# A change to a kernel

A Trainium2 kernel in raw Bass. Each change is traced through the code before it is run; then its result is given, and at the end why.

## The inputs

The reference program's inputs, by name, type and shape:

~~~text
x: float32 [16, 128, 128]
ctx_1024: float32 [16, 128, 128]
L0_attn_Wq: float32 [128, 128]
L0_attn_bq: float32 [128]
L0_attn_Wk: float32 [128, 128]
L0_attn_bk: float32 [128]
L0_attn_Wv: float32 [128, 128]
L0_attn_bv: float32 [128]
L0_attn_Wo: float32 [128, 128]
L0_attn_bo: float32 [128]
L0_xattn_Wq: float32 [128, 128]
L0_xattn_Wk: float32 [128, 128]
L0_xattn_Wv: float32 [128, 128]
L0_xattn_bv: float32 [128]
L0_xattn_Wo: float32 [128, 128]
L0_xattn_bo: float32 [128]
L0_ffn_router_w1: float32 [128, 128]
L0_ffn_router_w2: float32 [128, 16]
L0_ffn_w1: float32 [16, 128, 256]
L0_ffn_w2: float32 [16, 128, 256]
L0_ffn_w3: float32 [16, 256, 128]
~~~

## The kernel

This version passes the check below. Parts that the changes do not touch are left out, as marked.

~~~python
import numpy as np
import concourse.bass as bass
from concourse import mybir
from contextlib import ExitStack
B, S, D = 16, 128, 128
H, HD = 16, 8
E, CAP, F = 16, 32, 256
HT = 4
NG = B // HT
MT = F // 128
EPS = 1e-5
SCALE = HD ** -0.5
MASKED = -1e30
RSQRT_MAGIC = 1597463007
NEWTON = 3
LOW_BITS = 12
C_ID, C_IOTA = 0, 128
C_END = C_IOTA + CAP
WQ, WK, WV, WO, XQ, XK, XV, XO, RW1 = range(9)
BV, BO, XBV, XBO = range(4)
def constants():
    c = np.zeros((128, C_END), np.float32)
    c[:, C_ID:C_ID + 128] = np.eye(128)
    p = np.arange(128)
    c[:, C_IOTA:C_IOTA + CAP] = np.arange(1, CAP + 1)
    own = np.zeros((128, HT), np.float32)
    own[p, (p // HD) % HT] = 1.0
    q, k = p[:, None], p[None, :]
    causal = np.where(k <= q, 0.0, MASKED)
    strict = np.where((k < q) | ((q == 0) & (k == 0)), 0.0, MASKED)
    return np.concatenate([c, own], 1), np.stack([np.eye(128), causal, strict], 1).astype(np.float32)
def decoder_kernel(nc, x, ctx_t, consts, masks, weights, bias_cols, bias_rows, rw2, expert_w, scratch, out):
    f32, f32r, bf16, i32 = mybir.dt.float32, mybir.dt.float32r, mybir.dt.bfloat16, mybir.dt.int32
    ALU, ACT, AX = mybir.AluOpType, mybir.ActivationFunctionType, mybir.AxisListType
    ctx = ExitStack()
    with ctx:
        def sb(name, shape, dt=f32):
            return ctx.enter_context(nc.sbuf_tensor(name, shape, dt))
        def ps(name, shape):
            return ctx.enter_context(nc.psum_tensor(name, shape, f32))
        def sem(name):
            return ctx.enter_context(nc.semaphore(name))
        resid = sb("resid", [128, B, 128])
        kv = sb("kv", [128, 4 * B * 128])
        q_parts = kv[:, 0:1024].rearrange("p (s t) -> p s t", s=2)
        k_parts = kv[:, 1024:2048].rearrange("p (s t) -> p s t", s=2)
# ... lines 47 to 53 left out
        maskf = sb("maskf", [128, 3, 128])
        ident = cst[:, C_ID:C_ID + 128]
        iota = cst[:, C_IOTA:C_IOTA + CAP]
        own = cst[:, C_END:C_END + HT]
        ident_b = sb("ident_b", [128, 128], bf16)
        mask_b = [sb(f"mask_b{i}", [128, HT, 128], bf16) for i in range(2)]
        wt = sb("wt", [128, 9, 128])
        wo_own = [sb(f"wo_own{i}", [128, HT, 128]) for i in range(2)]
        bcol = sb("bcol", [128, 2])
        bq_scaled = sb("bq_scaled", [128, 1])
        brow = sb("brow", [128, 4, 128])
        table_in = sb("table_in", [128, 1])
        table_out = sb("table_out", [128, 4])
        rw2p = sb("rw2p", [128, 32])
        keys_bd = [sb(f"keys_bd{r}", [128, 4, HT, 128], f32r) for r in range(2)]
        values = [sb(f"values{r}", [128, 128]) for r in range(2)]
        probs = [work[:, 4096 + 1024 * u:5120 + 1024 * u].rearrange("p (h k) -> p h k", h=8) for u in (0, 1)]
        probs_t = [work[:, 6144 + 512 * i:6656 + 512 * i] for i in range(4)]
        neg_max = [sb(f"neg_max{u}", [128, 8]) for u in range(2)]
        sums = [sb(f"sums{r}", [128, H]) for r in range(2)]
        rec_small = sb("rec_small", [128, H])
        rec = [sb(f"rec{r}", [128, HT, 4, 32]) for r in range(2)]
        rec_t = [sb(f"rec_t{r}", [128, HT, 128]) for r in range(2)]
        heads = [sb(f"heads{r}", [128, HT, 128]) for r in range(2)]
        bn6 = sb("bn6", [128, B, 6])
        mv = sb("mv", [128, B, 2])
        var = sb("var", [128, B])
        rs = sb("rs", [128, B])
        tmp = sb("tmp", [128, B])
        rsi = sb("rsi", [128, B], i32)
        normed4 = sb("normed4", [128, HT, 128])
        normed4_t = sb("normed4_t", [128, HT, 128])
        ctx4 = sb("ctx4", [128, HT, 128])
        lneg = sb("lneg", [128, NG])
        zsum = sb("zsum", [128, NG])
        top = sb("top", [128, NG, CAP])
        tsum = sb("tsum", [128, NG])
        ones = sb("ones", [128, NG, 128])
        def by_group(area, i):
            return area[:, 512 * i:512 * i + 512].rearrange("p (g t) -> p g t", g=NG)
        norm_t = [by_group(kv, g) for g in range(NG)]
        hid = [by_group(kv, NG + g) for g in range(NG)]
        probs_e, left, picked = [by_group(kv, 2 * NG + i) for i in range(3)]
        norm = work[:, 0:2048].rearrange("p (b d) -> p b d", b=B)
        place = [by_group(work, 4 + i) for i in range(2)]
        place_t = [by_group(work, 6 + i) for i in range(2)]
        sel = [sb(f"sel{r}", [128, E, CAP]) for r in range(3)]
        selw = [sb(f"selw{r}", [128, E, CAP]) for r in range(2)]
        scatter = late[:, :].rearrange("p (b m t) -> p b m t", b=B, m=4)
        exp_in = kv[:, :].rearrange("p (e b c) -> p e b c", e=E, b=B)
# ... lines 104 to 112 left out
        score_p = ps("score_p", [128, 4, HT, 128])
        turn_p = [ps(f"turn_p{i}", [128, HT, 128]) for i in range(2)]
        heads_p = ps("heads_p", [128, HT, 128])
        aux_p = ps("aux_p", [128, HT, 128])
        banks = [score_p[:, i] for i in range(4)] + [turn_p[0][:], turn_p[1][:], heads_p[:], aux_p[:]]
# ... lines 118 to 132 left out
        s_split = sem("s_split")
        s_q_written = sem("s_q_written")
        s_k_written = sem("s_k_written")
# ... lines 136 to 144 left out
        s_rec = sem("s_rec")
        s_rec_turned = sem("s_rec_turned")
        s_rec_copied = sem("s_rec_copied")
        s_turned = sem("s_turned")
        s_turn_copied = sem("s_turn_copied")
        s_turn3_copied = sem("s_turn3_copied")
        s_mixed = sem("s_mixed")
        s_heads = sem("s_heads")
        s_projected = sem("s_projected")
        s_added = sem("s_added")
        s_norm = sem("s_norm")
        s_norm_t = sem("s_norm_t")
        s_norm_tc = sem("s_norm_tc")
        s_hid = sem("s_hid")
        s_hid_s = sem("s_hid_s")
        s_logits = sem("s_logits")
        s_lmax = sem("s_lmax")
        s_lexp = sem("s_lexp")
        s_place = sem("s_place")
        s_place_t = sem("s_place_t")
# ... lines 165 to 171 left out
        s_w = [sem(f"s_w{r}") for r in range(4)]
        s_gate = sem("s_gate")
        s_value = sem("s_value")
        s_silu = sem("s_silu")
        s_act = sem("s_act")
        s_y = sem("s_y")
        s_yc = sem("s_yc")
        s_yd = [sem(f"s_yd{r}") for r in range(2)]
        s_comb = sem("s_comb")
        s_fin = sem("s_fin")
        s_out = sem("s_out")
        COMBINE_BANKS = (6, 7, 0, 1, 2, 3, 4, 5)
        STACKED = 16 * 4
        CONSTS = 16 * 6
        block = ctx.enter_context(nc.Block())
        JOBS = 2 * B
        PREPS = JOBS // HT
        def at_least(n, least):
            return not isinstance(n, int) or n >= least
        def steps(engine, step, slot):
            step(0)
            with engine.Fori(1, 3) as k:
                step(k, SELF)
            step(3)
            step(4)
            with engine.Fori(5, 7) as k:
                step(k, CROSS)
            step(7)
            slot(JOBS, 0, PREPS)
            slot(JOBS + 1, 1, PREPS)
        SELF, CROSS = 0, 1
        KEYS, QUERIES, VALUES, TURN = range(4)
        def kind_of(n, kind):
            return kind if not isinstance(n, int) else SELF if n < B else CROSS
        def has_next(k):
            return not isinstance(k, int) or k < PREPS - 1
        def next_kind(k, kind):
            return kind if not isinstance(k, int) else SELF if k + 1 < NG else CROSS
        def batches_of(q, kind):
            return (q if kind == SELF else q - NG) * HT
        def batches_ahead(k, kind):
            return (k + 2) % NG * HT if isinstance(k, int) else ((2 if kind == SELF else 6) - k) * (B - HT)
        def parity(k, kind):
            return k % 2 if isinstance(k, int) else k * -1 + (2 if kind == SELF else 6)
        def next_parity(k, kind):
            return (k + 1) % 2 if isinstance(k, int) else k - (1 if kind == SELF else 5)
        def newton(vector, engine, cols):
            v, y, w = var[:, cols], rs[:, cols], tmp[:, cols]
            for i in range(NEWTON):
                if i > 0:
                    engine.drain()
                vector.tensor_tensor(w, y, y, ALU.mult)
                engine.drain()
                vector.tensor_tensor(w, w, v, ALU.mult)
                engine.drain()
                vector.tensor_scalar(w, w, -0.5, 1.5, ALU.mult, ALU.add)
                engine.drain()
                last = vector.tensor_tensor(y, y, w, ALU.mult)
            return last
        @block.sync
        def _(sp):
            for g in range(NG):
                sp.dma_start(resid[:, HT * g:HT * g + HT, :],
                             x[HT * g:HT * g + HT].rearrange("b s d -> s b d")).then_inc(s_x[g], 16)
                if g == 0:
                    sp.dma_start(cst[:], consts).then_inc(s_const, 16)
                    sp.dma_start(wt[:], weights).then_inc(s_const, 16)
                    sp.dma_start(maskf[:], masks).then_inc(s_const, 16)
                    sp.dma_start(bcol[:], bias_cols).then_inc(s_const, 16)
                    sp.dma_start(brow[:], bias_rows).then_inc(s_const, 16)
            sp.wait_ge(s_pool_const, 1)
            sp.dma_start(rw2p[:, 0:E], rw2).then_inc(s_const, 16)
            sp.dma_start(ctx_all, ctx_t).then_inc(s_ctx, 16)
            def stack(q, r):
                sp.wait_ge(s_split, q * 2 + 1)
                sp.dma_start(scratch[KEYS], k_parts).then_inc(s_k_written, 16)
                if at_least(q, 2):
                    sp.wait_ge(s_keys, q * 4 - 4)
                sp.wait_ge(s_k_written, q * 16 + 16)
                for s in range(4):
                    sp.dma_start(k_stack[32 * s:32 * s + 32, r].rearrange("p g b t -> p g (b t)"),
                                 scratch[KEYS, :, (0, 1, 0, 1)[s], :].rearrange("(g p) t -> p g t", g=4)).then_inc(s_k_stack, 16)
                sp.wait_ge(s_split, q * 2 + 2)
                sp.dma_start(scratch[QUERIES], q_parts).then_inc(s_q_written, 16)
                sp.wait_ge(s_q_written, q * 16 + 16)
                for b in range(HT):
                    if at_least(q, 1):
                        sp.wait_ge(s_scored, (q * 4 + b) * 2 - 6)
                    for s in range(4):
                        sp.dma_start(q_stack[b][32 * s:32 * s + 32],
                                     scratch[QUERIES, :, (0, 0, 1, 1)[s], 128 * b:128 * b + 128]
                                     .rearrange("(g p) t -> p g t", g=4)).then_inc(s_q_stack[b], 16)
            stack(0, 0)
            stack(1, 1)
            with sp.Fori(1, PREPS // 2) as q2:
                for r in range(2):
                    stack(q2 * 2 + r, r)
            def load(e, e4):
                sp.dma_start(ws[e4][:], expert_w[e]).then_inc(s_w[e4], 16)
            def spread(m, e4):
                sp.wait_ge(s_yc, m * 4 + e4 + 1)
                for b4 in range(HT):
                    dst = exp_out_g[CAP * e4:CAP * e4 + CAP, :, b4, m, :]
                    sp.dma_start(dst, y_s[e4 % 2][CAP * b4:CAP * b4 + CAP, :, :]).then_inc(s_yd[e4 % 2], 16)
            for e4 in range(4):
                load(e4, e4)
            with sp.Fori(0, E // 4 - 1) as m:
                for e4 in range(4):
                    sp.wait_ge(s_y, m * 4 + e4 + 1)
                    load(m * 4 + e4 + 4, e4)
                    spread(m, e4)
            for e4 in range(4):
                spread(E // 4 - 1, e4)
            for g in range(NG):
                sp.wait_ge(s_fin, NG + g + 1)
                sp.dma_start(out[HT * g:HT * g + HT].rearrange("b s d -> s b d"),
                             resid[:, HT * g:HT * g + HT, :]).then_inc(s_out, 16)
            sp.wait_ge(s_out, 16 * NG)
        @block.tensor
        def _(pe):
            pe.wait_ge(s_const, CONSTS)
            def piece(q, i, kind, bank):
# ... lines 294 to 300 left out
                elif i == QUERIES:
                    pe.wait_ge(s_n4c, q + 1)
                    nc.tensor.matmul(bank, wt[:, wq, :], normed4_t[:], start=True, stop=True).then_inc(s_qp, 1)
                elif i == KEYS:
                    if kind == CROSS:
                        pe.wait_ge(s_ctx4, q - NG + 1)
                    else:
                        pe.wait_ge(s_n4c, q + 1)
                    nc.tensor.matmul(bank, wt[:, wk, :], source[:], start=True, stop=True).then_inc(s_kp, 1)
                else:
                    for b in range(HT):
# ... lines 312 to 331 left out
            def turn(n, g):
                if g % 2 == 0:
                    pe.wait_ge(s_exped, n * 2 + g // 2 + 1)
                if g >= 2:
                    pe.wait_ge(s_turn_copied, n * 3 + g - 1)
                elif at_least(n, 1):
                    pe.wait_ge((s_turn_copied, s_turn3_copied)[g], (n * 3, n)[g])
                for j in range(HT):
                    last = nc.tensor.transpose(turn_p[g % 2][:, j, :], probs[g // 2][:, HT * (g % 2) + j, :], ident)
                last.then_inc(s_turned, 1)
            def mix(n, r, g):
                if g == 0:
                    pe.wait_ge(s_v, n + 1)
                    if at_least(n, 1):
                        pe.wait_ge(s_added, n)
                if g < 3:
                    pe.wait_ge(s_turn_copied, n * 3 + g + 1)
                else:
                    pe.wait_ge(s_turn3_copied, n + 1)
                rows = slice(32 * g, 32 * g + 32)
                last = nc.tensor.matmul(heads_p[rows], values[r][:, rows], probs_t[g], start=True, stop=True)
                if g == 3:
                    last.then_inc(s_mixed, 1)
            def turn_rec(n, r, b, k):
                pe.wait_ge(s_rec, n + 1)
                if b == 0 and not (isinstance(k, int) and k == PREPS):
                    pe.wait_ge(s_n4c, k + 2)
                elif not has_next(k):
                    pe.wait_ge(s_rec_copied, n)
                elif b == VALUES + 1:
                    pe.wait_ge(s_v_out, k + 2)
                else:
                    pe.wait_ge(s_qk_out, k * 2 + 2 + b)
                for j in range(HT):
                    last = nc.tensor.transpose(aux_p[:, j, :], rec[r][:, j].rearrange("p g w -> p (g w)"), ident)
                last.then_inc(s_rec_turned, 1)
            def project(n, r, kind):
                pe.wait_ge(s_heads, n + 1)
                for j in range(HT):
                    last = nc.tensor.matmul(heads_p[:, 0, :], heads[r][:, j, :], wo_own[kind][:, j, :],
                                            start=(j == 0), stop=(j == HT - 1))
                last.then_inc(s_projected, 1)
            def slot(n, b, k, kind=None):
                r = b % 2
                has, has1, has2 = not isinstance(n, int) or n < JOBS, at_least(n, 1) and (not isinstance(n, int) or n <= JOBS), at_least(n, 2)
                if has:
                    score(n, b, 0, kind_of(n, kind))
                if has2:
                    project(n - 2, r, kind_of(n - 2 if isinstance(n, int) else n, kind))
                if has1:
                    turn(n - 1, 0)
                    turn(n - 1, 1)
                    turn_rec(n - 1, 1 - r, b, k)
                if has:
                    score(n, b, 1, kind_of(n, kind))
                if has1:
                    mix(n - 1, 1 - r, 0)
                    mix(n - 1, 1 - r, 1)
                    turn(n - 1, 2)
                    turn(n - 1, 3)
                if has_next(k) and has:
                    if has1:
                        pe.wait_ge(s_rec_copied, n)
                    piece(k + 2 if b == TURN else k + 1, b, next_kind(k, kind), aux_p[:])
                if has1:
                    mix(n - 1, 1 - r, 2)
                    mix(n - 1, 1 - r, 3)
            def step(k, kind=None):
                for b in range(HT):
                    slot(k * HT + b, b, k, kind)
            steps(pe, step, slot)
            pe.wait_ge(s_rec_copied, JOBS)
            pe.wait_ge(s_turn3_copied, JOBS)
            nc.tensor.matmul(banks[4], wt[:, RW1, :], normed4_t[:], start=True, stop=True).then_inc(s_hid, 1)
            for g in range(1, NG):
                pe.wait_ge(s_norm, g)
                for b in range(HT):
                    last = nc.tensor.transpose(banks[g][:, b, :], norm[:, HT * g + b, :], ident)
                last.then_inc(s_norm_t, 1)
            for g in range(1, NG):
                pe.wait_ge(s_norm_tc, g)
                nc.tensor.matmul(banks[4 + g], wt[:, RW1, :], norm_t[g], start=True, stop=True).then_inc(s_hid, 1)
            for g in range(NG):
                pe.wait_ge(s_hid_s, g + 1)
                for b in range(HT):
                    last = nc.tensor.matmul(banks[0][32 * b:32 * b + 32, g, :], rw2p[:], hid[g][:, b, :],
                                            start=True, stop=True)
                last.then_inc(s_logits, 1)
            for i in range(2):
                pe.wait_ge(s_place, i + 1)
                for g in range(NG):
                    last = nc.tensor.transpose(banks[1 + i][:, g, :], place[i][:, g, :], ident)
                last.then_inc(s_place_t, 1)
            def gather(b):
                pe.wait_ge(s_sel, b + 1)
                if b >= 2:
                    pe.wait_ge(s_gat_copied, b - 1)
                nc.tensor.matmul(banks[4 + b % 2], norm[:, b, :], sel[b % 3][:], start=True, stop=True).then_inc(s_gathered, 1)
            gather(0)
            for b in range(B):
                if b < B - 1:
# ... lines 433 to 436 left out
                for m in range(4):
                    last = nc.tensor.transpose(banks[6 + b % 2][:, m, :], selw[b % 2][:, 4 * m:4 * m + 4, :], ident)
                last.then_inc(s_scat, 1)
            def gate_value(e, e4):
                pe.wait_ge(s_w[e4], (e - e4) * 4 + 16)
                for m in range(MT):
                    if not (isinstance(e, int) and e == 0):
                        pe.wait_ge(s_act, e * MT + m - 1)
                    cols = slice(128 * m, 128 * m + 128)
                    nc.tensor.matmul(banks[m], w1s[e4][:, cols], exp_in[:, e], start=True, stop=True).then_inc(s_gate, 1)
                    nc.tensor.matmul(banks[2 + m], w2s[e4][:, cols], exp_in[:, e], start=True, stop=True).then_inc(s_value, 1)
            def outputs(e, e4):
                r = e4 % 2
                pe.wait_ge(s_act, e * MT + MT)
                if not (isinstance(e, int) and e < 2):
                    pe.wait_ge(s_yc, e - 1)
                for g in range(NG):
                    for m in range(MT):
                        last = nc.tensor.matmul(banks[4 + r][:, g, :], act_s[r][:, m, 128 * g:128 * g + 128],
                                                w3s[e4][:, m, :], start=(m == 0), stop=(m == MT - 1))
                last.then_inc(s_y, 1)
# ... lines 458 to 467 left out
            def combine(g, bank, ms):
                for b in range(HT):
                    for m in ms:
                        last = nc.tensor.matmul(banks[bank][:, b, :], scatter[:, HT * g + b, m, :], exp_out[:, HT * g + b, m, :],
                                                start=(m == ms[0]), stop=(m == ms[-1]))
                last.then_inc(s_comb, 1)
# ... lines 474 to 484 left out
        def _(act):
            def load_table(i, function):
                nc.scalar.activation(table_out[:, i:i + 1], table_in[:], function)
            act.wait_ge(s_pool_const, 1)
            load_table(0, ACT.Exp)
            act.wait_ge(s_const, CONSTS)
            def piece(q, i, kind, bank):
                if i == TURN:
                    act.wait_ge(s_n4t, q + 1)
                    if at_least(q, 1):
                        act.wait_ge(s_qp, q)
                        act.wait_ge(s_vp, q)
                    nc.scalar.copy(normed4_t[:], bank).then_inc(s_n4c, 1)
                elif i in (QUERIES, KEYS):
                    done, stacked = ((s_kp, [s_k_stack]), (s_qp, s_q_stack))[i]
                    act.wait_ge(done, q + 1)
                    if at_least(q, 1):
                        for stack in stacked:
                            act.wait_ge(stack, q * STACKED)
                    to, bank = (k_parts, q_parts)[i][:, 1, :], bank.rearrange("p b t -> p (b t)")
                    if kind == SELF:
                        last = nc.scalar.activation(to, bank, ACT.Identity, bias=(bcol[:, 1:2], bq_scaled[:])[i],
                                                    scale=(1.0, SCALE)[i])
                    else:
                        last = nc.scalar.activation(to, bank, ACT.Copy, scale=(1.0, SCALE)[i])
                    last.then_inc(s_qk_out, 1)
            piece(0, TURN, SELF, banks[0])
            act.wait_ge(s_dve_const, 1)
            piece(0, KEYS, SELF, banks[1])
            piece(0, QUERIES, SELF, banks[2])
            piece(1, TURN, SELF, aux_p[:])
            def exps(n, r, u):
                act.wait_ge(s_maxed, n * 2 + u + 1)
                if at_least(n, 1):
                    act.wait_ge(s_turned, n * 4 + 2 * u - 2)
                if at_least(n, 2) and u == 0:
                    act.wait_ge(s_rec, n - 1)
                for h in range(8):
                    last = nc.scalar.activation(probs[u][:, h, :], score_p[:, 2 * u + h // HT, h % HT, :], ACT.Exp,
                                                bias=neg_max[u][:, h:h + 1], accum_out=sums[r][:, 8 * u + h:8 * u + h + 1])
                last.then_inc(s_exped, 1)
            def slot(n, b, k, kind=None):
                has = not isinstance(n, int) or n < JOBS
                has1 = at_least(n, 1) and (not isinstance(n, int) or n <= JOBS)
                if has:
                    exps(n, b % 2, 0)
                if at_least(n, 1) and (not isinstance(n, int) or n <= JOBS):
                    act.wait_ge(s_rec_turned, n)
                    if at_least(n, 3):
                        act.wait_ge(s_heads, n - 2)
                    nc.scalar.copy(rec_t[1 - b % 2][:], aux_p[:]).then_inc(s_rec_copied, 1)
                if has1:
                    act.wait_ge(s_turned, n * 4)
                    nc.scalar.copy(probs_t[3], turn_p[1][:].rearrange("p a b -> p (a b)")).then_inc(s_turn3_copied, 1)
                if has:
                    exps(n, b % 2, 1)
                    if has_next(k) and b != VALUES:
                        piece(k + 2 if b == TURN else k + 1, b, next_kind(k, kind), aux_p[:])
            def step(k, kind=None):
                for b in range(HT):
                    slot(k * HT + b, b, k, kind)
            steps(act, step, slot)
            load_table(1, ACT.Silu)
            for g in range(1, NG):
                act.wait_ge(s_norm_t, g)
                nc.scalar.copy(norm_t[g], banks[g]).then_inc(s_norm_tc, 1)
            for g in range(NG):
                act.wait_ge(s_hid, g + 1)
                nc.scalar.activation(hid[g], banks[4 + g], ACT.Silu).then_inc(s_hid_s, 1)
            load_table(2, ACT.Exp)
            for g in range(NG):
                if g == 0:
                    act.wait_ge(s_lmax, 1)
                nc.scalar.activation(probs_e[:, g, :], banks[0][:, g, :], ACT.Exp, bias=lneg[:, g:g + 1],
                                     accum_out=zsum[:, g:g + 1]).then_inc(s_lexp, 1)
            load_table(3, ACT.Silu)
            act.wait_ge(s_place_t, 2)
            nc.scalar.copy(place_t[1], banks[2]).then_inc(s_place_c, 1)
            with act.Fori(0, B // 2) as b2:
                for r in range(2):
                    act.wait_ge(s_gathered, b2 * 2 + r + 1)
                    nc.scalar.copy(exp_in[:, :, b2 * 2 + r, :],
                                   banks[4 + r].rearrange("p a b -> p (a b)").rearrange("p (e c) -> p e c", e=E)
                                   ).then_inc(s_gat_copied, 1)
            def silu(e):
                for m in range(MT):
                    act.wait_ge(s_gate, e * MT + m + 1)
                    if not (isinstance(e, int) and e == 0):
                        act.wait_ge(s_act, e * MT + m - 1)
                    nc.scalar.activation(gate_s[m][:], banks[m], ACT.Silu).then_inc(s_silu, 1)
            def copy_out(e, e4):
                act.wait_ge(s_y, e + 1)
                if not (isinstance(e, int) and e < 2):
                    act.wait_ge(s_yd[e4 % 2], (e - e4) * 8 * HT + 16 * HT * (e4 // 2))
                nc.scalar.copy(y_s[e4 % 2][:], banks[4 + e4 % 2]).then_inc(s_yc, 1)
            silu(0)
            for e4 in range(3):
                silu(e4 + 1)
                copy_out(e4, e4)
            with act.Fori(1, E // 4) as m4:
                for e4 in range(4):
                    silu(m4 * 4 + e4)
                    if e4 == 0:
                        act.wait_ge(s_y, m4 * 4)
                        act.wait_ge(s_yd[1], m4 * 32 * HT - 16 * HT)
                        nc.scalar.copy(y_s[1][:], banks[5]).then_inc(s_yc, 1)
                    else:
                        copy_out(m4 * 4 + e4 - 1, e4 - 1)
            copy_out(E - 1, 3)
        @block.gpsimd
        def _(pool):
            nc.gpsimd.memset(table_in[:], 0.0)
            nc.gpsimd.memset(rw2p[:], 0.0).then_inc(s_pool_const, 1)
            nc.gpsimd.memset(ones[:, :, 1:128], 1.0)
            nc.gpsimd.memset(ones[:, :, 0:1], 0.0).then_inc(s_pool_const, 1)
            def add_bias(q, kind):
                pool.wait_ge(s_n4, q + 1)
                group = resid[:, bass.ds(batches_of(q, kind), HT), :]
                row = brow[:, BO if kind == SELF else XBO, :].unsqueeze(1).broadcast_to([128, HT, 128])
                nc.gpsimd.tensor_tensor(group, group, row, ALU.add).then_inc(s_biased, 1)
            def fetch_keys(n, r, b, stacked, ring):
                pool.wait_ge(s_k_stack, stacked * STACKED)
                if at_least(n, 2):
                    pool.wait_ge(s_scored, n * 2 - 2)
                nc.gpsimd.tensor_tensor(keys_bd[r][:], k_stack[:, ring, :, b, :].unsqueeze(2).broadcast_to([128, 4, HT, 128]),
                                        own.unsqueeze(1).unsqueeze(3).broadcast_to([128, 4, HT, 128]), ALU.mult
                                        ).then_inc(s_keys, 1)
            def fetch_values(n, r, kind, k):
                pool.wait_ge(s_v_out, k + 1)
                if at_least(n, 2):
                    pool.wait_ge(s_mixed, n - 1)
                nc.gpsimd.tensor_copy(values[r][:], vt[:, n if kind == SELF else n - B, :]).then_inc(s_v, 1)
            pool.wait_ge(s_const, CONSTS)
            fetch_keys(0, 0, 0, 1, 0)
            add_bias(0, SELF)
            def step(k, kind=None):
                for b in range(HT):
                    n = k * HT + b
                    fetch_values(n, b % 2, kind_of(n, kind), k)
                    if b == 0 and has_next(k) and next_kind(k, kind) == CROSS:
                        group = ctx_all[:, bass.ds(k + 1 - NG, 1), :]
                        pool.wait_ge(s_ctx, 16)
                        nc.gpsimd.tensor_copy(ctx4[:].rearrange("p b t -> p (b t)").unsqueeze(1), group).then_inc(s_ctx4, 1)
                    if b < 3:
                        fetch_keys(n + 1, (b + 1) % 2, b + 1, k + 1, parity(k, kind))
# ... lines 630 to 639 left out
            def no_slot(n, b, k):
                pass
            steps(pool, step, no_slot)
            pool.wait_ge(s_place_c, 1)
            for b in range(B):
# ... lines 645 to 648 left out
                nc.gpsimd.tensor_tensor(selw[b % 2][:], sel[b % 3][:], weight.unsqueeze(2).broadcast_to([128, E, CAP]),
                                        ALU.mult).then_inc(s_selw, 1)
        @block.vector
        def _(dve):
            def stats(first, col):
                for i in range(HT):
                    nc.vector.bn_stats(bn6[:, col + i, :], resid[:, first + i, :])
                dve.drain()
                for i in range(HT):
                    nc.vector.bn_aggr(mv[:, col + i, :], bn6[:, col + i, :])
            def first_guess(cols):
                v, i = var[:, cols], rsi[:, cols]
                dve.drain()
                nc.vector.tensor_scalar(v, mv[:, cols, 1], EPS, None, ALU.add)
                dve.drain()
                nc.vector.tensor_scalar(i, v.bitcast(i32), 1, None, ALU.logical_shift_right)
                dve.drain()
                return nc.vector.tensor_scalar(rs[:, cols].bitcast(i32), i, -1.0, float(RSQRT_MAGIC), ALU.mult, ALU.add)
            def rsqrt(cols):
                first_guess(cols)
                dve.drain()
                newton(nc.vector, dve, cols)
                dve.drain()
            def normalise(first, col, target=None, count=0):
                if not (isinstance(count, int) and count == 0):
                    dve.wait_ge(s_n4t, count)
                for b in range(HT):
                    last = nc.vector.tensor_scalar((normed4 if target is None else target)[:, b, :], resid[:, first + b, :], mv[:, bass.ds(col + b, 1), 0],
                                                   rs[:, bass.ds(col + b, 1)], ALU.subtract, ALU.mult)
                return last
# ... lines 679 to 686 left out
            for i, w in enumerate((WO, XO)):
                last = nc.vector.tensor_tensor(wo_own[i][:], wt[:, w, :].unsqueeze(1).broadcast_to([128, HT, 128]),
                                               own.unsqueeze(2).broadcast_to([128, HT, 128]), ALU.mult)
            nc.vector.tensor_scalar(bq_scaled[:], bcol[:, 0:1], SCALE, None, ALU.mult).then_inc(s_dve_const, 1)
            def values_out(q, kind, bank):
                dve.wait_ge(s_vp, q + 1)
                row = brow[:, BV if kind == SELF else XBV, :].unsqueeze(1).broadcast_to([128, HT, 128])
                nc.vector.tensor_tensor(vt[:, bass.ds(batches_of(q, kind), HT), :], bank, row, ALU.add).then_inc(s_v_out, 1)
            def split(q, i):
                parts = (k_parts, q_parts)[i]
                dve.wait_ge(s_qk_out, q * 2 + i + 1)
                high, low = parts[:, 0, :], parts[:, 1, :]
                nc.vector.tensor_scalar(high.bitcast(i32), low.bitcast(i32), LOW_BITS, LOW_BITS,
                                        ALU.logical_shift_right, ALU.logical_shift_left)
                dve.drain()
                nc.vector.tensor_tensor(low, low, high, ALU.subtract).then_inc(s_split, 1)
            split(0, KEYS)
            split(0, QUERIES)
            values_out(0, SELF, banks[3])
            for g in range(1, NG):
                dve.wait_ge(s_x[g], 16)
# ... lines 708 to 710 left out
            def maximum(n, u):
                dve.wait_ge(s_scored, n * 2 + u + 1)
                nc.vector.tensor_reduce(neg_max[u][:], score_p[:, 2 * u:2 * u + 2].rearrange("p a h k -> p (a h) k"),
                                        AX.X, ALU.max, negate=True).then_inc(s_maxed, 1)
            def copy_turned(n, g):
                dve.wait_ge(s_turned, n * 4 + g + 1)
                nc.vector.tensor_copy(probs_t[g], turn_p[g % 2][:].rearrange("p a b -> p (a b)")).then_inc(s_turn_copied, 1)
            def slot(n, b, k, kind=None):
                r = b % 2
                has, has1, has2 = not isinstance(n, int) or n < JOBS, at_least(n, 1) and (not isinstance(n, int) or n <= JOBS), at_least(n, 2)
                ahead = has and has_next(k)
                if has:
                    maximum(n, 0)
                if has1:
                    dve.wait_ge(s_exped, n * 2)
                    nc.vector.reciprocal(rec_small[:], sums[1 - r][:])
                    dve.drain()
                    if at_least(n, 3):
                        dve.wait_ge(s_rec_turned, n - 2)
                    nc.vector.tensor_copy(rec[1 - r][:], rec_small[:].rearrange("p (g j) -> p j g", j=HT).unsqueeze(3)
                                          .broadcast_to([128, HT, 4, 32])).then_inc(s_rec, 1)
                if has2:
                    batch = n - 2 if kind_of(n - 2 if isinstance(n, int) else n, kind) == SELF else n - 2 - B
                    if b == 2:
                        dve.wait_ge(s_biased, k + 1)
                    dve.wait_ge(s_projected, n - 1)
                    nc.vector.tensor_tensor(resid[:, batch, :], heads_p[:, 0, :], resid[:, batch, :], ALU.add).then_inc(s_added, 1)
                if ahead and b in (QUERIES + 1, KEYS + 1):
                    split(k + 1, b - 1)
                if has1:
                    copy_turned(n - 1, 0)
                    copy_turned(n - 1, 1)
                if has:
                    maximum(n, 1)
                if has1:
                    copy_turned(n - 1, 2)
                if ahead and b == VALUES:
                    values_out(k + 1, next_kind(k, kind), aux_p[:])
                if has1:
                    dve.wait_ge(s_rec_copied, n)
                    dve.wait_ge(s_mixed, n)
                    nc.vector.tensor_tensor(heads[1 - r][:], heads_p[:], rec_t[1 - r][:], ALU.mult).then_inc(s_heads, 1)
                if ahead and b == 0:
                    stats(batches_ahead(k, kind), 0)
                    first_guess(slice(0, HT)).then_inc(s_stats, 1)
                elif ahead and b == 2:
                    dve.wait_ge(s_rs, k + 1)
                    normalise(batches_ahead(k, kind), 0, count=k + 2).then_inc(s_n4, 1)
                elif has and not has_next(k) and b < 3:
                    stats(b * HT, b * HT)
                    if b == 2:
                        first_guess(slice(0, 3 * HT)).then_inc(s_stats, 1)
                if isinstance(n, int) and n == JOBS:
                    dve.wait_ge(s_rs, PREPS)
                    for g in range(3):
                        last = normalise(g * HT, g * HT, norm[:, HT * g:HT * g + HT])
                        if g > 0:
                            last.then_inc(s_norm, 1)
            def step(k, kind=None):
                for b in range(HT):
                    slot(k * HT + b, b, k, kind)
            steps(dve, step, slot)
            dve.wait_ge(s_added, JOBS)
            stats(B - HT, B - HT)
            rsqrt(slice(B - HT, B))
            normalise(B - HT, B - HT, norm[:, B - HT:B]).then_inc(s_norm, 1)
            dve.wait_ge(s_logits, NG)
            nc.vector.tensor_reduce(lneg[:], banks[0], AX.X, ALU.max, negate=True).then_inc(s_lmax, 1)
            for i in range(CAP // 8):
                source = probs_e if i == 0 else left
                for g in range(NG):
                    if i == 0:
                        dve.wait_ge(s_lexp, g + 1)
                    nc.vector.max(top[:, g, 8 * i:8 * i + 8], source[:, g, :])
                dve.drain()
                for g in range(NG):
                    nc.vector.match_replace(left[:, g, :], top[:, g, 8 * i:8 * i + 8], source[:, g, :], -1.0)
                dve.drain()
            nc.vector.tensor_scalar(picked, left, 0.0, None, ALU.is_lt)
            nc.vector.reduce_sum(tsum[:], top[:], AX.X)
            dve.drain()
            dve.wait_ge(s_pool_const, 2)
            nc.vector.tensor_tensor_scan(left.rearrange("p g t -> p (g t)"), ones[:].rearrange("p g t -> p (g t)"),
                                         picked.rearrange("p g t -> p (g t)"), 0.0, ALU.mult, ALU.add)
            nc.vector.scalar_tensor_tensor(tsum[:], zsum[:], 1e-9, tsum[:], ALU.mult, ALU.add)
            dve.drain()
            nc.vector.tensor_tensor(place[0], left, picked, ALU.mult).then_inc(s_place, 1)
            nc.vector.reciprocal(tsum[:], tsum[:])
            dve.drain()
            for g in range(NG):
                last = nc.vector.scalar_tensor_tensor(place[1][:, g, :], probs_e[:, g, :], tsum[:, g:g + 1],
                                                      picked[:, g, :], ALU.mult, ALU.mult)
            last.then_inc(s_place, 1)
            dve.wait_ge(s_place_t, 1)
            nc.vector.tensor_copy(place_t[0], banks[1])
            dve.drain()
            def select(b):
                if b >= 3:
                    dve.wait_ge(s_selw, b - 2)
                    dve.wait_ge(s_gathered, b - 2)
                slots = place_t[0][:, b // HT, 32 * (b % HT):32 * (b % HT) + E]
                nc.vector.tensor_tensor(sel[b % 3][:], slots.unsqueeze(2).broadcast_to([128, E, CAP]),
                                        iota.unsqueeze(1).broadcast_to([128, E, CAP]), ALU.is_equal).then_inc(s_sel, 1)
            select(0)
            select(1)
            for b in range(B):
                if b < B - 2:
                    select(b + 2)
                dve.wait_ge(s_scat, b + 1)
                nc.vector.tensor_copy(scatter[:, b, :, :], banks[6 + b % 2]).then_inc(s_scat_copied, 1)
            def activate(e, r):
                for m in range(MT):
                    dve.wait_ge(s_silu, e * MT + m + 1)
                    dve.wait_ge(s_value, e * MT + m + 1)
                    if not (isinstance(e, int) and e < 2):
                        dve.wait_ge(s_y, e - 1)
                    nc.vector.tensor_tensor(act_s[r][:, m, :], gate_s[m][:], banks[2 + m].rearrange("p a b -> p (a b)"),
                                            ALU.mult).then_inc(s_act, 1)
            activate(0, 0)
            activate(1, 1)
# ... lines 831 to 833 left out
            for i in range(2 * NG):
# ... lines 835 to 837 left out
                tokens = resid[:, HT * (i % NG):HT * (i % NG) + HT, :]
                nc.vector.tensor_tensor(tokens, banks[COMBINE_BANKS[i]], tokens, ALU.add).then_inc(s_fin, 1)
def kernel(x, ctx_1024, L0_attn_Wq, L0_attn_bq, L0_attn_Wk, L0_attn_bk, L0_attn_Wv, L0_attn_bv, L0_attn_Wo, L0_attn_bo,
           L0_xattn_Wq, L0_xattn_Wk, L0_xattn_Wv, L0_xattn_bv, L0_xattn_Wo, L0_xattn_bo,
# ... lines 842 to 863 left out
    aps = {k: nc.dram_tensor(k, v.shape, mybir.dt.from_np(v.dtype), kind="ExternalInput").ap() for k, v in arrays.items()}
    out = nc.dram_tensor("out", (B, S, D), mybir.dt.float32, kind="ExternalOutput").ap()
    scratch = nc.dram_tensor("scratch", (2, 128, 2, HT * S), mybir.dt.float32, kind="Internal").ap()
# ... lines 867 to 869 left out
~~~

## The check

Each version is built for the chip and then run in the instruction-level simulator with its race detector on. The run must end, and the outputs must be finite and agree with the reference within bounds. A version can fail by a data race, a semaphore race, a deadlock, NaN or inf, wrong values, a read of memory that it has not written, or a refusal by the build. The simulator fills memory that was never written with NaN and refuses most reads of bytes that still belong to an earlier tile.

## Change 1, to the kernel above

~~~diff
--- before.py
+++ after.py
@@ -72,8 +72,8 @@
         neg_max = [sb(f"neg_max{u}", [128, 8]) for u in range(2)]
         sums = [sb(f"sums{r}", [128, H]) for r in range(2)]
         rec_small = sb("rec_small", [128, H])
-        rec = [sb(f"rec{r}", [128, HT, 4, 32]) for r in range(2)]
-        rec_t = [sb(f"rec_t{r}", [128, HT, 128]) for r in range(2)]
+        rec = [sb(f"rec{r}", [128, H, HD]) for r in range(2)]
+        rec_t = [sb(f"rec_t{r}", [128, 128]) for r in range(2)]
         heads = [sb(f"heads{r}", [128, HT, 128]) for r in range(2)]
         bn6 = sb("bn6", [128, B, 6])
         mv = sb("mv", [128, B, 2])
@@ -242,17 +242,17 @@
             sp.wait_ge(s_pool_const, 1)
             sp.dma_start(rw2p[:, 0:E], rw2).then_inc(s_const, 16)
             sp.dma_start(ctx_all, ctx_t).then_inc(s_ctx, 16)
-            def stack(q, r):
-                sp.wait_ge(s_split, q * 2 + 1)
-                sp.dma_start(scratch[KEYS], k_parts).then_inc(s_k_written, 16)
+            def write_parts(q, i):
+                sp.wait_ge(s_split, q * 2 + i + 1)
+                sp.dma_start(scratch[i], (k_parts, q_parts)[i]).then_inc((s_k_written, s_q_written)[i], 16)
+            def stack_keys(q, r):
                 if at_least(q, 2):
                     sp.wait_ge(s_keys, q * 4 - 4)
                 sp.wait_ge(s_k_written, q * 16 + 16)
                 for s in range(4):
                     sp.dma_start(k_stack[32 * s:32 * s + 32, r].rearrange("p g b t -> p g (b t)"),
                                  scratch[KEYS, :, (0, 1, 0, 1)[s], :].rearrange("(g p) t -> p g t", g=4)).then_inc(s_k_stack, 16)
-                sp.wait_ge(s_split, q * 2 + 2)
-                sp.dma_start(scratch[QUERIES], q_parts).then_inc(s_q_written, 16)
+            def stack_queries(q):
                 sp.wait_ge(s_q_written, q * 16 + 16)
                 for b in range(HT):
                     if at_least(q, 1):
@@ -261,7 +261,15 @@
                         sp.dma_start(q_stack[b][32 * s:32 * s + 32],
                                      scratch[QUERIES, :, (0, 0, 1, 1)[s], 128 * b:128 * b + 128]
                                      .rearrange("(g p) t -> p g t", g=4)).then_inc(s_q_stack[b], 16)
-            stack(0, 0)
+            def stack(q, r):
+                write_parts(q, KEYS)
+                stack_keys(q, r)
+                write_parts(q, QUERIES)
+                stack_queries(q)
+            write_parts(0, KEYS)
+            write_parts(0, QUERIES)
+            stack_keys(0, 0)
+            stack_queries(0)
             stack(1, 1)
             with sp.Fori(1, PREPS // 2) as q2:
                 for r in range(2):
@@ -362,9 +370,7 @@
                     pe.wait_ge(s_v_out, k + 2)
                 else:
                     pe.wait_ge(s_qk_out, k * 2 + 2 + b)
-                for j in range(HT):
-                    last = nc.tensor.transpose(aux_p[:, j, :], rec[r][:, j].rearrange("p g w -> p (g w)"), ident)
-                last.then_inc(s_rec_turned, 1)
+                nc.tensor.transpose(aux_p[:, 0, :], rec[r][:].rearrange("p h i -> p (h i)"), ident).then_inc(s_rec_turned, 1)
             def project(n, r, kind):
                 pe.wait_ge(s_heads, n + 1)
                 for j in range(HT):
@@ -400,23 +406,34 @@
                 for b in range(HT):
                     slot(k * HT + b, b, k, kind)
             steps(pe, step, slot)
-            pe.wait_ge(s_rec_copied, JOBS)
-            pe.wait_ge(s_turn3_copied, JOBS)
-            nc.tensor.matmul(banks[4], wt[:, RW1, :], normed4_t[:], start=True, stop=True).then_inc(s_hid, 1)
-            for g in range(1, NG):
+            def turn_tokens(g):
                 pe.wait_ge(s_norm, g)
                 for b in range(HT):
                     last = nc.tensor.transpose(banks[g][:, b, :], norm[:, HT * g + b, :], ident)
                 last.then_inc(s_norm_t, 1)
-            for g in range(1, NG):
-                pe.wait_ge(s_norm_tc, g)
-                nc.tensor.matmul(banks[4 + g], wt[:, RW1, :], norm_t[g], start=True, stop=True).then_inc(s_hid, 1)
-            for g in range(NG):
+            def hidden(g):
+                if g > 0:
+                    pe.wait_ge(s_norm_tc, g)
+                nc.tensor.matmul(banks[4 + g], wt[:, RW1, :], (norm_t[g] if g else normed4_t[:]), start=True, stop=True).then_inc(s_hid, 1)
+            def logits(g):
                 pe.wait_ge(s_hid_s, g + 1)
                 for b in range(HT):
                     last = nc.tensor.matmul(banks[0][32 * b:32 * b + 32, g, :], rw2p[:], hid[g][:, b, :],
                                             start=True, stop=True)
                 last.then_inc(s_logits, 1)
+            pe.wait_ge(s_rec_copied, JOBS)
+            pe.wait_ge(s_turn3_copied, JOBS)
+            pe.wait_ge(s_added, JOBS)
+            hidden(0)
+            for g in range(1, NG - 1):
+                turn_tokens(g)
+            for g in range(1, NG - 1):
+                hidden(g)
+            for g in range(NG - 1):
+                logits(g)
+            turn_tokens(NG - 1)
+            hidden(NG - 1)
+            logits(NG - 1)
             for i in range(2):
                 pe.wait_ge(s_place, i + 1)
                 for g in range(NG):
@@ -532,7 +549,7 @@
                     act.wait_ge(s_rec_turned, n)
                     if at_least(n, 3):
                         act.wait_ge(s_heads, n - 2)
-                    nc.scalar.copy(rec_t[1 - b % 2][:], aux_p[:]).then_inc(s_rec_copied, 1)
+                    nc.scalar.copy(rec_t[1 - b % 2][:], aux_p[:, 0, :]).then_inc(s_rec_copied, 1)
                 if has1:
                     act.wait_ge(s_turned, n * 4)
                     nc.scalar.copy(probs_t[3], turn_p[1][:].rearrange("p a b -> p (a b)")).then_inc(s_turn3_copied, 1)
@@ -544,19 +561,26 @@
                 for b in range(HT):
                     slot(k * HT + b, b, k, kind)
             steps(act, step, slot)
-            load_table(1, ACT.Silu)
-            for g in range(1, NG):
+            def copy_tokens(g):
                 act.wait_ge(s_norm_t, g)
                 nc.scalar.copy(norm_t[g], banks[g]).then_inc(s_norm_tc, 1)
-            for g in range(NG):
+            def silu_hidden(g):
                 act.wait_ge(s_hid, g + 1)
                 nc.scalar.activation(hid[g], banks[4 + g], ACT.Silu).then_inc(s_hid_s, 1)
+            def exp_logits(g):
+                act.wait_ge(s_lmax, 1 if g < NG - 1 else 2)
+                nc.scalar.activation(probs_e[:, g, :], banks[0][:, g, :], ACT.Exp, bias=lneg[:, g:g + 1],
+                                     accum_out=zsum[:, g:g + 1]).then_inc(s_lexp, 1)
+            load_table(1, ACT.Silu)
+            for g in range(1, NG - 1):
+                copy_tokens(g)
+            for g in range(NG - 1):
+                silu_hidden(g)
+            copy_tokens(NG - 1)
+            silu_hidden(NG - 1)
             load_table(2, ACT.Exp)
             for g in range(NG):
-                if g == 0:
-                    act.wait_ge(s_lmax, 1)
-                nc.scalar.activation(probs_e[:, g, :], banks[0][:, g, :], ACT.Exp, bias=lneg[:, g:g + 1],
-                                     accum_out=zsum[:, g:g + 1]).then_inc(s_lexp, 1)
+                exp_logits(g)
             load_table(3, ACT.Silu)
             act.wait_ge(s_place_t, 2)
             nc.scalar.copy(place_t[1], banks[2]).then_inc(s_place_c, 1)
@@ -727,8 +751,7 @@
                     dve.drain()
                     if at_least(n, 3):
                         dve.wait_ge(s_rec_turned, n - 2)
-                    nc.vector.tensor_copy(rec[1 - r][:], rec_small[:].rearrange("p (g j) -> p j g", j=HT).unsqueeze(3)
-                                          .broadcast_to([128, HT, 4, 32])).then_inc(s_rec, 1)
+                    nc.vector.tensor_copy(rec[1 - r][:], rec_small[:].unsqueeze(2).broadcast_to([128, H, HD])).then_inc(s_rec, 1)
                 if has2:
                     batch = n - 2 if kind_of(n - 2 if isinstance(n, int) else n, kind) == SELF else n - 2 - B
                     if b == 2:
@@ -749,7 +772,8 @@
                 if has1:
                     dve.wait_ge(s_rec_copied, n)
                     dve.wait_ge(s_mixed, n)
-                    nc.vector.tensor_tensor(heads[1 - r][:], heads_p[:], rec_t[1 - r][:], ALU.mult).then_inc(s_heads, 1)
+                    nc.vector.tensor_tensor(heads[1 - r][:], heads_p[:], rec_t[1 - r][:].unsqueeze(1).broadcast_to([128, HT, 128]),
+                                            ALU.mult).then_inc(s_heads, 1)
                 if ahead and b == 0:
                     stats(batches_ahead(k, kind), 0)
                     first_guess(slice(0, HT)).then_inc(s_stats, 1)
@@ -774,18 +798,22 @@
             stats(B - HT, B - HT)
             rsqrt(slice(B - HT, B))
             normalise(B - HT, B - HT, norm[:, B - HT:B]).then_inc(s_norm, 1)
-            dve.wait_ge(s_logits, NG)
-            nc.vector.tensor_reduce(lneg[:], banks[0], AX.X, ALU.max, negate=True).then_inc(s_lmax, 1)
-            for i in range(CAP // 8):
-                source = probs_e if i == 0 else left
-                for g in range(NG):
-                    if i == 0:
-                        dve.wait_ge(s_lexp, g + 1)
-                    nc.vector.max(top[:, g, 8 * i:8 * i + 8], source[:, g, :])
-                dve.drain()
-                for g in range(NG):
-                    nc.vector.match_replace(left[:, g, :], top[:, g, 8 * i:8 * i + 8], source[:, g, :], -1.0)
-                dve.drain()
+            def largest(groups):
+                dve.wait_ge(s_logits, groups[-1] + 1)
+                nc.vector.tensor_reduce(lneg[:, groups[0]:groups[-1] + 1], banks[0][:, groups[0]:groups[-1] + 1, :],
+                                        AX.X, ALU.max, negate=True).then_inc(s_lmax, 1)
+                for i in range(CAP // 8):
+                    source = probs_e if i == 0 else left
+                    for g in groups:
+                        if i == 0:
+                            dve.wait_ge(s_lexp, g + 1)
+                        nc.vector.max(top[:, g, 8 * i:8 * i + 8], source[:, g, :])
+                    dve.drain()
+                    for g in groups:
+                        nc.vector.match_replace(left[:, g, :], top[:, g, 8 * i:8 * i + 8], source[:, g, :], -1.0)
+                    dve.drain()
+            largest(range(NG - 1))
+            largest(range(NG - 1, NG))
             nc.vector.tensor_scalar(picked, left, 0.0, None, ALU.is_lt)
             nc.vector.reduce_sum(tsum[:], top[:], AX.X)
             dve.drain()
~~~

### Trace

**1. The diff, hunk by hunk.**
- Allocation: `rec[r]` becomes [128,16,8] and `rec_t[r]` becomes [128,128]; both shrink.
- SP: `stack` is split into `write_parts`, `stack_keys` and `stack_queries`. For q=0 both writes to `scratch` come first. Semaphores: s_split, s_k_written, s_q_written, s_k_stack, s_q_stack.
- PE `turn_rec`: one transpose into `aux_p[:, 0, :]`.
- PE tail: `turn_tokens`, `hidden` and `logits` run groups 0..2 first, then group 3. A wait s_added >= JOBS is new. Banks 0 to 7.
- ACT: copies 128 columns into `rec_t`. The tail is reordered, and `exp_logits` waits s_lmax 1, or 2 for g=3.
- DVE: `rec` is a broadcast copy to [128,16,8]; `heads` multiplies by `rec_t` broadcast over j; `largest` runs for groups 0..2, then 3.

**2. Reciprocal layout.** Does the smaller table give each head its own reciprocal? `rec` column 8h+i holds 1/sum of head h, so after the transpose row p holds head p//8. `mix` writes rows 32g..32g+31 from `values[r][:, rows]` and `probs_t[g]`, so row 32g+8a+i, block j, pairs value head 4g+a with probabilities of head 4g+j. `wo_own` carries `own[p, (p // HD) % HT]`, nonzero only where a=j. There p//8 = 4g+j, the right head. Where a differs from j the product changes but stays finite (exponentials at most 1, a finite reciprocal) and meets a zero weight. Values are preserved.

**3. Shapes and written bytes.** `rec_small[:].unsqueeze(2)` broadcast to [128,16,8] matches the output. The transpose takes [128,128] fp32 with `ident` into 128 columns of one bank. ACT reads exactly `aux_p[:, 0, :]`, the columns just written. `rec_t[...].unsqueeze(1)` broadcast to [128,4,128] matches `heads_p`. The DVE multiply has one PSUM input and one SBUF input. No unwritten column is read.

**4. Reuse of rec and rec_t.** At n=3 DVE rewrites the buffer of n=1 after s_rec_turned >= 1, the count for job 0, which used that buffer. ACT rewrites `rec_t` after s_heads >= 1, again job 0. At n=32 the waits are 30 for job 31's buffer, last used by job 29, whose count is 30. The counts are exact, and each instruction still increments once per job.

**5. SP order for q=0.** Keys wait s_split 1 and queries wait s_split 2. DVE runs `split(0, KEYS)` and `split(0, QUERIES)` before anything that depends on the stacks. `scratch[0]` and `scratch[1]` are separate. `stack_keys(0,0)` waits s_k_written 16 and `stack_queries(0)` waits s_q_written 16. Could `stack(1,1)` overwrite `scratch[KEYS]` under the q=0 reads? It waits s_split 3, which follows s_qk_out 3, whose ACT piece waits s_k_stack >= 64. All four reads have landed. Queries have the same chain through the four s_q_stack waits at 64. For q>=2 the order of the old function is reproduced.

**6. PE tail, reuse before group 3.** `hidden(2)` writes banks[6], which is `heads_p`. Formerly s_norm 3, coming after DVE's wait on s_added, stood before it. Now the new `pe.wait_ge(s_added, JOBS)` puts it behind the last DVE read of `heads_p`. `hidden(0)` writes banks[4], and s_turn_copied for the final turn of that bank precedes the final add on DVE. ACT's early `silu_hidden(0)` into `kv` also follows that PE wait, so loop readers of `kv` that formerly preceded the final add still do.

**7. Deadlock in the tail?** DVE increments s_norm to 3 before entering `largest`. PE finishes logits 0..2 using s_norm 1 and 2, s_norm_tc 1 and 2, and s_hid_s 1..3, which ACT supplies in that order. Then `turn_tokens(3)` gives s_norm_t 3, ACT copies (s_norm_tc 3), `hidden(3)` gives s_hid 4, ACT gives s_hid_s 4, and `logits(3)` gives s_logits 4. DVE's first reduction needs only s_logits 3. ACT then serves exps 0..2 on s_lmax 1; DVE consumes s_lexp 1..3, waits s_logits 4 and raises s_lmax to 2; exp 3 follows. There is no cycle.

**8. Bank 0 during the split.** Formerly DVE waited s_logits NG, so PE had finished with bank 0 before DVE or ACT read it. Now DVE waits `groups[-1] + 1` = 3 and reads `banks[0][:, 0:3, :]` on all partitions. PE's `logits(3)` writes `banks[0][32*b:32*b+32, 3, :]`, in the same 2 KiB bank and all four quadrants. What holds PE until that read ends? Its waits are s_norm 3 (raised before the reduction), s_norm_tc 3 and s_hid_s 4, both from ACT, which at that point has not waited on s_lmax. No wait leads back to s_lmax 1. The write and the DVE read are unordered.

**9. ACT on the same bank.** After `silu_hidden(3)`, ACT loads a table and runs `exp_logits(0)` on s_lmax 1. The same silu releases PE's `logits(3)`. ACT reads columns 0..127 of bank 0 with no wait on s_logits 4, so this pair is unordered too. Do disjoint columns excuse it? The Trainium skill's PSUM page says that a TensorE write and a ScalarE or VectorE access to one bank and quadrant collide even at disjoint columns, and that guarding must be by bank × quadrant, not address. By duration, the reduction and the table load may usually finish first, but nothing enforces that.

**10. The rest of the router.** DVE's second reduction reads bank 0 after s_lexp 3, so it does not overlap ACT's exps 0..2, and exp 3 waits s_lmax 2. `lneg[:, 3:4]` is written before it is read. `match_replace` fills `left` for groups 0..2 and then 3, all before `picked`. `zsum` is complete by s_lexp 4. `place` transposes write banks 1 and 2 well after ACT's copies from them.

**11. Weighing.** kernel, piece, score and step are partly left out, but both sides of bank 0 are printed. Layout, counts and progress hold. The one fault is bank 0: PE's group 3 logits against DVE's maximum over groups 0..2, and against ACT's first exponentials. The forecast is a data race reported as a PSUM bank conflict. The doubt is that the bytes are disjoint and that the usual timing keeps the accesses apart, in which case a byte-level or time-based detector would let it through.

Verdict before the run: it fails with a data race (chance of passing: 36 in 100).

### Result

The version failed with a data race.

~~~text
PsumBankConflict: PSUM bank conflict (core 0): PE WRITE(score_p) and the earlier Activation READ(score_p) both use PSUM bank 0, partitions 0-31, and nothing orders them: the earlier instruction is Activation instruction #614 and engine PE is only synchronized with Activation instructions through #610.
Prior Instruction I-3337 : ACT Activation wait:S[s_lmax]>=1 out=[dt.float32@kv_set+4352:[[8192, 128], [1, 128]], dt.float32@zsum_set+2:[[4, 128], [1, 1]]] in=[dt.float32@score_p_set+256:[[2048, 128], [1, 128]], dt.float32@lneg_set+2:[[4, 128], [1, 1]], 1, 0] func=ActivationFunctionType.Exp  update:S[s_lexp]++1
Current Instruction I-2053 :  PE Matmult wait:S[s_hid_s]>=4 out=[dt.float32@score_p_set+384:[[2048, 32], [1, 128]]] in=[dt.float32@kv_set+3584:[[8192, 128], [1, 128]], dt.float32@rw2p_set:[[32, 128], [1, 32]]] start_tensor_calc=True stop_tensor_calc=True tile_size=(128, 32) tile_position=(0, 0) 
~~~

## Trying a fix

Steps 8 and 9 found this fault. The PE write at `score_p_set+384` is `logits(NG - 1)`; the Activation read at +256 is `exp_logits(2)`, #614. PE's `s_hid_s` wait for 4 reaches only `silu_hidden(3)`, #610. PE needs a wait on `s_lexp`, which also covers DVE's reduction.

~~~diff
--- before.py
+++ after.py
@@ -434,4 +434,5 @@
             turn_tokens(NG - 1)
             hidden(NG - 1)
+            pe.wait_ge(s_lexp, NG - 1)
             logits(NG - 1)
             for i in range(2):
~~~

With `s_lexp` at 3, exponentials 0 to 2 have finished with bank 0, and so has DVE's first reduction, whose `s_lmax` they awaited. No cycle arises: those exponentials need only `silu_hidden(3)`, fed by `hidden(3)` before the new wait, and three groups of logits. The fourth `s_lexp` increment follows `s_lmax` 2 and hence the new wait. The remaining risk is a later fault, perhaps in a left-out line, that the first report hid. Chance of passing: 92 in 100.

The patched version passed the check.

The patched version passed; it was not run on a chip. The wait cures the fault: PE's group 3 logits now follow each earlier read of bank 0. It gives up their overlap with the first reduction and the exponentials of groups 0 to 2. Group 3's transposes, its `hidden` matmul and the early start of `largest` stay. Writing group 3's logits to another free bank, and reading them there, would be another mend.

## Why change 1 failed

The deciding rule is that PSUM is guarded by bank and quadrant, whatever the columns; the Trainium skill's PSUM page states it. Before the change `dve.wait_ge(s_logits, NG)` kept DVE, and ACT behind `s_lmax`, off bank 0 until PE had written all its logits.

A chip has the same hazard: that page measures such overlaps as PSUM_COLLISION with bad read data.

The trace in hindsight. Step 9 decided the case, and step 8 found the matching DVE pair. The message does not name that pair; the patched version orders it too, since the exponentials counted by `s_lexp` come after the reduction. The result settles the doubt in step 11: disjoint bytes do not excuse the pair for the checker, and it judges by ordering.

To carry over. When work on one PSUM bank is split so that one engine may start on it before another has finished, check that every two accesses by different engines to the same bank and quadrant are ordered, even where the columns are disjoint.
